# A change to a kernel

A Trainium2 kernel in raw Bass. Each change is traced through the code before it is run; then its result is given, and at the end why.

## The inputs

From the reference program:

~~~python
kernel_name = 'mk_adj_ffn_d2_adj_r2_599d93'
~~~

The reference program's inputs, by name, type and shape:

~~~text
x: float32 [64, 128, 128]
adj: int32 [128, 128]
L0_gnn_W: float32 [8, 128, 16]
L0_gnn_a_src: float32 [8, 16]
L0_gnn_a_dst: float32 [8, 16]
L0_gnn_beta_tilde: float32 []
L0_gnn_W_out: float32 [128, 128]
L0_ffn_W_fx: float32 [512, 128]
L0_ffn_b_fx: float32 [512]
L0_ffn_W_x: float32 [512, 128]
L0_ffn_b_x: float32 [512]
L0_ffn_W_slice: float32 [64, 64]
L0_ffn_b_slice: float32 [64]
L0_ffn_temperature: float32 [1, 8, 1, 1]
L0_ffn_hy_in_w: float32 [1168, 512]
L0_ffn_hy_conv_w: float32 [640, 3]
L0_ffn_hy_conv_b: float32 [640]
L0_ffn_hy_dt_bias: float32 [8]
L0_ffn_hy_A_log: float32 [8]
L0_ffn_hy_D: float32 [8]
L0_ffn_hy_fcD_w: float32 [8, 512]
L0_ffn_hy_norm_w: float32 [512]
L0_ffn_hy_out_w: float32 [512, 512]
L0_ffn_out_w: float32 [128, 512]
L0_ffn_out_b: float32 [128]
L1_gnn_W: float32 [128, 128]
L1_gnn_a: float32 [256, 1]
L1_ffn_router_w: float32 [8, 128]
L1_ffn_w1: float32 [8, 341, 128]
L1_ffn_w2: float32 [8, 128, 341]
L1_ffn_w3: float32 [8, 341, 128]
~~~

## The kernel

This version passes the check below. Parts that the changes do not touch are left out, as marked.

~~~python
from contextlib import ExitStack
import concourse.bass as bass
from concourse import mybir
F32 = mybir.dt.float32
BF16 = mybir.dt.bfloat16
I32 = mybir.dt.int32
ALU = mybir.AluOpType
ACT = mybir.ActivationFunctionType
AX = mybir.AxisListType
ds = bass.ds
P = 128
H0, DH = 8, 16
HF, PF = 8, 64
G = 64
# ... lines 15 to 17 left out
KC = DI // P
E8, HID = 8, 341
HCH = [128, 128, 85]
GB = 8
# ... lines 22 to 26 left out
    last = max(lag for lag, _ in stages)
# ... lines 28 to 64 left out
        PS = root.enter_context(nc.psum_tensor("PS", [P, 8, 512], F32))
# ... lines 66 to 117 left out
def ln_vector(C, dve, s_var, s_std):
# ... lines 119 to 133 left out
    dve.reciprocal(RS, std)
    dve.drain()
def ln_scalar(C, act, s_var, s_std):
    B = C["B"]
    act.wait_ge(s_var, 1)
    act.activation(C["LT6"][:, 2 * B:3 * B], C["LT6"][:, B:2 * B], ACT.Sqrt).then_inc(s_std, 1)
def normalise(C, dve, dst, b):
    return dve.tensor_scalar(dst, C["xs"](b), C["MU"][:, ds(b, 1)], C["RS"][:, ds(b, 1)], ALU.subtract, ALU.mult)
def project(C, tag, ctx, wcols, load, VS):
    nc, B, NQ, sem, tile, PS = C["nc"], C["B"], C["NQ"], C["sem"], C["tile"], C["PS"]
# ... lines 144 to 148 left out
    with nc.Block() as block:
# ... lines 150 to 161 left out
        def _(act):
            ln_scalar(C, act, s_var, s_std)
            def evac_t(q, r):
                act.wait_ge(s_tr, q + 1)
                wait(act, s_pr, q - 1)
                act.copy(xnT[:, r % 2, :], PS[:, r % 2, :]).then_inc(s_xnT, 1)
            def evac_p(q, r):
                act.wait_ge(s_pr, q + 1)
                act.copy(VS[:, ds(q * 4 * wcols, 4 * wcols)].rearrange("p (k n) -> p k n", k=2),
# ... lines 171 to 191 left out
    nc, B, NQ, sem, tile, PS = C["nc"], C["B"], C["NQ"], C["sem"], C["tile"], C["PS"]
# ... lines 193 to 263 left out
def gnn0(C):
    nc, io, B, NQ, sem, tile, PS = C["nc"], C["io"], C["B"], C["NQ"], C["sem"], C["tile"], C["PS"]
    IDF = C["IDF"]
    WC = P + 2 * H0
    with ExitStack() as ctx:
# ... lines 269 to 345 left out
        with ExitStack() as c2:
# ... lines 347 to 358 left out
            with nc.Block() as block:
# ... lines 360 to 422 left out
                def _(dve):
# ... lines 424 to 433 left out
                    def norm(b, r):
# ... lines 435 to 437 left out
                        dve.reciprocal(rec[:, r % 2, :], o[:, :, DH])
# ... lines 439 to 449 left out
                def _(act):
                    def copy_a(b, r):
                        act.wait_ge(s_av, b + 1)
                        wait(act, s_bk, b - 1)
                        act.copy(AV[:, r % 2, :], PS[:, 4, 0:2 * P]).then_inc(s_ac, 1)
                    def copy_t(b, r):
                        act.wait_ge(s_ht, b + 1)
                        wait(act, s_y, b - 1)
                        act.copy(hnT[:, r % 2, :], PS[:, 6, 0:P]).then_inc(s_hc, 1)
# ... lines 459 to 468 left out
def ffn0(C):
    nc, io, B, sem, tile, PS = C["nc"], C["io"], C["B"], C["sem"], C["tile"], C["PS"]
# ... lines 471 to 473 left out
    NT = GB // 2
    N = GB * G
    with ExitStack() as ctx:
# ... lines 477 to 494 left out
        ON1 = T("ON1", [P, 1])
# ... lines 496 to 508 left out
        with ExitStack() as c2, nc.Block() as block:
# ... lines 510 to 553 left out
            def _(dve):
# ... lines 555 to 557 left out
                dve.memset(ON1[:, :], 1.0)
# ... lines 559 to 561 left out
                dve.reciprocal(rt[:, :], rt[:, :])
# ... lines 563 to 589 left out
                for f, hi, lo in ((Win, winh, winl), (Who, whoh, whol)):
                    dve.tensor_copy(hi[:, :, :], f)
                    dve.drain()
                    dve.tensor_tensor(lo[:, :, :], f, hi[:, :, :], ALU.subtract)
# ... lines 594 to 617 left out
        stl = T("stl", [P, KC, N], BF16)
        zs = T("zs", [P, KC, N])
# ... lines 620 to 622 left out
        dv = T("dv", [P, 3, NT * 16])
        dtA = T("dtA", [P, NT * 16])
        xd = T("xd", [P, NT * 8])
        Rf = T("Rf", [P, 2, N])
        Dec = T("Dec", [P, N])
        CBl = T("CBl", [P, NT, G])
        CBu = T("CBu", [P, NT, G])
        Wl = T("Wl", [P, N])
        Wu = T("Wu", [P, N])
        XX = T("XX", [P, 3, N])
        R8 = T("R8", [P, GB])
        UU = T("UU", [P, 2, DI])
        ygh, ygl, sq, otT = sth, stl, cx, cx
        (s_xn, s_tr, s_xnT, s_lg, s_nm, s_mt, s_mT, s_lm, s_E, s_sw, s_T, s_swt, s_swT, s_Tn, s_Tt, s_TT, s_rt, s_R,
         s_st, s_sth, s_stl, s_z, s_tz, s_zs, s_u, s_c0, s_c1, s_tc, s_cx, s_dt, s_v, s_sp, s_dv, s_Rf, s_seg, s_Dec,
         s_cb, s_CB, s_W, s_Wp, s_xt, s_xd, s_xdv, s_XX, s_Y, s_yg, s_ygh, s_ygl, s_sq, s_sqs, s_ss, s_ms, s_sd, s_R8, s_ot,
         s_otT, s_U, s_UU, s_UV, s_o, s_X, s_null) = (sem("b2_" + x) for x in
                      ("xn tr xnT lg nm mt mT lm E sw T swt swT Tn Tt TT rt R st sth stl z tz zs u c0 c1 tc cx dt v sp "
                       "dv Rf seg Dec cb CB W Wp xt xd xdv XX Y yg ygh ygl sq sqs ss ms sd R8 ot otT U UU UV o X null").split())
        POINTS = 4 * GB + 4
        def groups(eng, front, back):
            for k in range(POINTS):
                front(0, k, 0)
            if NG == 1:
                back(0, 0, False)
                return
            back(0, 0, True)
            mid = NG - 2
            if mid >= 2:
                with eng.Fori(0, mid // 2) as q:
                    back(q * 2 + 1, 1, True)
                    back(q * 2 + 2, 0, True)
            if mid % 2:
                back(NG - 2, (NG - 2) % 2, True)
            back(NG - 1, (NG - 1) % 2, False)
        def pair_cols(a, t):
            return a[:, :, t * P:(t + 1) * P]
        with nc.Block() as block:
            @block.tensor
            def _(pe):
                def front(g, k, par):
                    j, p = k // 4, k % 4
                    b = g * GB + j
                    if p == 0 and j < GB:
                        pe.wait_ge(s_xn, b + 1)
                        wait(pe, s_mT, b)
                        pe.transpose(PS[:, 4, 0:P], xn[:, j % 2, 0:P], IDF[:, :]).then_inc(s_tr, 1)
                    if p == 1:
                        if j < GB:
                            pe.wait_ge(s_xnT, b + 1)
                            wait(pe, s_E, b)
                            pe.matmul(PS[:, 5, :], xnT[:, :], WXS[:, :], start=True, stop=False)
                            pe.matmul(PS[:, 5, :], ONB[:, :], LBP[:, :], start=False, stop=True).then_inc(s_lg, 1)
                        if j >= 1:
                            wait(pe, s_sw, b)
                            wait(pe, s_Tn, b - 1)
                            wait(pe, s_TT, b - 1)
                            for c in range(KC):
                                o = PS[:, 6, c * 129:(c + 1) * 129] if c < 3 else PS[:, 4, 256:256 + 129]
                                last = pe.matmul(o, sw[:, (j - 1) % 2, c * P:(c + 1) * P], xn[:, (j - 1) % 2, :],
                                                 start=True, stop=True)
                            last.then_inc(s_T, 1)
                            for c in range(KC):
                                last = pe.transpose(PS[:, 7, c * P:(c + 1) * P], sw[:, (j - 1) % 2, c * P:(c + 1) * P],
                                                    IDF[:, :])
                            last.then_inc(s_swt, 1)
                    if p == 2 and j < GB:
                        pe.wait_ge(s_nm, b + 1)
                        wait(pe, s_Tn, b)
                        pe.transpose(PS[0:8, 4, 0:P // 2].bitcast(BF16), nm[:, :], IDB[:, :]).then_inc(s_mt, 1)
                    if p == 3:
                        if j < GB:
                            pe.wait_ge(s_mT, b + 1)
                            pe.matmul(PS[:, 5, :], mT[:, :], SELH[:, :], start=False, stop=True,
                                      skip_group_check=True).then_inc(s_lm, 1)
                        if j >= 1:
                            wait(pe, s_Tn, b)
                            wait(pe, s_swT, b)
                            for c in range(KC):
                                last = pe.transpose(PS[:, 7, c * P:(c + 1) * P], Tn[:, c * P:(c + 1) * P], IDF[:, :])
                            last.then_inc(s_Tt, 1)
                def back(g, par, more):
                    pts = [0]
                    def point():
# ... lines 707 to 714 stand in the diff
                        if s is not None:
                            last.then_inc(s, 1)
                        return last
                    wait(pe, s_X, g * GB)
                    pe.sem_inc(s_null, 1)
                    pe.transpose(PS[0:32, 2, 0:64], RT[0:64, :], IDF[0:64, 0:64])
                    pe.transpose(PS[0:32, 3, 0:64], RT[64:128, :], IDF[64:128, 64:128]).then_inc(s_rt, 1)
                    wait(pe, s_TT, g * GB + GB)
                    wait(pe, s_UU, g * GB)
                    wait(pe, s_UV, g * GB)
                    def tokens(c):
                        for h2 in range(2):
                            h = 2 * c + h2
                            pe.matmul(PS[64 * h2:64 * h2 + 64, c, :], WfxT[:, h * 64:h * 64 + 64],
                                      TT[:, :, h * G:(h + 1) * G], start=True, stop=False)
                    def bias(c):
                        pe.matmul(PS[:, c, :], BFX[:, c * P:(c + 1) * P], R[:, :], start=False,
                                  stop=True).then_inc(s_st, 1)
                    tokens(0)
                    tokens(1)
                    pe.wait_ge(s_R, g + 1)
                    bias(0)
                    bias(1)
                    point()
                    for c in (2, 3):
                        tokens(c)
# ... lines 741 to 755 stand in the diff
                        q = slice(t * P, (t + 1) * P)
# ... lines 757 to 769 stand in the diff
                        last = pe.matmul(PS[64 * (j % 2):64 * (j % 2) + 64, 3, (j // 2) * G:(j // 2 + 1) * G],
                                         cB[:, 0, j * G:(j + 1) * G], cB[:, 1, j * G:(j + 1) * G], start=True, stop=True)
                    last.then_inc(s_cb, 1)
                    point()
                    for t in range(NT):
                        n = g * NT + t
                        pe.wait_ge(s_Rf, n + 1)
                        wait(pe, s_Dec, n)
                        pe.matmul(PS[:, 0, :], UF[:, :], Rf[:, 0, :], start=True, stop=False)
                        pe.matmul(PS[:, 0, :], UB[:, :], Rf[:, 1, :], start=False, stop=True).then_inc(s_seg, 1)
                        wait(pe, s_XX, n)
                        pe.wait_ge(s_v, g + 1)
                        for c in range(KC):
                            last = pe.transpose(PS[:, 1, c * P:(c + 1) * P], cx[:, c, t * P:(t + 1) * P], IDF[:, :])
                        last.then_inc(s_xt, 1)
                        point()
                        pe.wait_ge(s_XX, n + 1)
                        pe.wait_ge(s_W, n + 1)
                        pe.wait_ge(s_Wp, n + 1)
                        if t == 0:
                            pe.wait_ge(s_CB, g + 1)
                        for r in range(2):
                            wait(pe, s_yg, (n - 1) * 2 + r + 1)
                            q = slice(64 * r, 64 * r + 64)
                            for c in range(KC):
                                col = c * G
                                pe.matmul(PS[:, 2 + r, col:col + G], XX[q, 2, c * P:(c + 1) * P],
                                          IDF[q, 64 * r:64 * r + 64], start=True, stop=False)
                                for h2 in range(2):
                                    h = 2 * c + h2
                                    o = PS[64 * h2:64 * h2 + 64, 2 + r, col:col + G]
                                    pe.matmul(o, XX[q, 0, h * 64:(h + 1) * 64], Wl[q, h * G:(h + 1) * G],
                                              start=False, stop=False)
                                    last = pe.matmul(o, XX[q, 1, h * 64:(h + 1) * 64], Wu[q, h * G:(h + 1) * G],
                                                     start=False, stop=True)
# ... lines 805 to 820 stand in the diff
                               lambda k: whol[:, k, m * P:(m + 1) * P], lambda k: ygh[:, k, :],
                               lambda k: ygl[:, k, :], s_ot)
                        point()
                    pe.wait_ge(s_otT, g * 4 + 4)
                    for j in range(GB + 1):
                        if j < GB:
                            b = g * GB + j
                            wait(pe, s_UU, b)
                            wait(pe, s_UV, b)
                            pe.sem_inc(s_null, 1)
                            for h2 in range(2):
                                q = slice(64 * h2, 64 * h2 + 64)
                                for c in range(KC):
                                    last = pe.matmul(PS[q, h2, c * P:(c + 1) * P], otT[q, c, j * G:(j + 1) * G],
                                                     WoT2[q, c * P:(c + 1) * P], start=True, stop=True)
                            last.then_inc(s_U, 1)
                            point()
                        if j >= 1:
                            b = g * GB + j - 1
                            pe.wait_ge(s_UU, b + 1)
                            pe.wait_ge(s_UV, b + 1)
                            wait(pe, s_X, b - 1)
                            o = PS[:, 2 + (j - 1) % 2, 0:P]
                            pe.matmul(o, ONB[:, :], OBP[:, :], start=True, stop=False)
                            for c in range(KC):
                                last = pe.matmul(o, swT[:, par, j - 1, c * P:(c + 1) * P],
                                                 UU[:, (j - 1) % 2, c * P:(c + 1) * P], start=False, stop=(c == KC - 1))
                            last.then_inc(s_o, 1)
                    assert pts[0] >= POINTS
                groups(pe, front, back)
            @block.vector
            def _(dve):
                dve.memset(xn[:, :, P:P + 1], 1.0)
                dve.memset(CBl[:, :, :], 0.0)
                dve.memset(CBu[:, :, :], 0.0)
                dve.drain()
                def norm(g, j):
                    b = g * GB + j
                    wait(dve, s_T, b - 1)
                    normalise(C, dve, xn[:, j % 2, 0:P], b).then_inc(s_xn, 1)
                def front(g, k, par):
                    j, p = k // 4, k % 4
                    b = g * GB + j
                    if p == 0:
                        if j == 0:
                            norm(g, 0)
                        if j >= 1:
                            i = (j - 1) % 2
                            wait(dve, s_E, b)
                            e3 = E[:, :].rearrange("p (h g) -> p h g", g=G)
                            dve.tensor_reduce(Z[:, :], e3, AX.X, ALU.add)
                            dve.drain()
                            dve.reciprocal(rZ[:, :], Z[:, :])
                            dve.drain()
                            wait(dve, s_swt, b - 2)
                            dve.tensor_tensor(sw[:, i, :].rearrange("p (h g) -> p h g", g=G), e3,
                                              rZ[:, :].unsqueeze(2).broadcast_to([P, HF, G]), ALU.mult).then_inc(s_sw, 1)
                    if p == 1 and j < GB:
                        dve.wait_ge(s_lg, b + 1)
                        wait(dve, s_mt, b)
                        dve.tensor_reduce(nm[:, :], PS[:, 5, :].rearrange("p (h g) -> p h g", g=G),
                                          AX.X, ALU.max, negate=True).then_inc(s_nm, 1)
                    if p == 2 and j >= 1:
                        wait(dve, s_T, b)
                        t3 = PS[:, 6, 0:387].rearrange("p (c n) -> p c n", n=129)
                        dve.tensor_copy(sn[:, 0:3], t3[:, :, P])
                        dve.tensor_copy(sn[:, 3:4], PS[:, 4, 256 + P:257 + P])
                        dve.drain()
                        dve.tensor_scalar(rs[:, :], sn[:, :], 1e-5, None, ALU.add)
                        dve.drain()
                        dve.reciprocal(rs[:, :], rs[:, :])
                        dve.drain()
                        wait(dve, s_Tt, b - 1)
                        dve.tensor_tensor(Tn[:, 0:384].rearrange("p (c n) -> p c n", n=P), t3[:, :, 0:P],
                                          rs[:, 0:3].unsqueeze(2).broadcast_to([P, 3, P]), ALU.mult)
                        dve.tensor_scalar(Tn[:, 384:512], PS[:, 4, 256:256 + P], rs[:, 3:4], None, ALU.mult)
                        if j == 1:
                            wait(dve, s_rt, g)
                        dve.tensor_tensor(RT[:, (j - 1) * KC:j * KC], sn[:, :], rs[:, :], ALU.mult)
                        dve.drain().then_inc(s_Tn, 1)
                    if p == 3 and j < GB - 1:
                        norm(g, j + 1)
                def back(g, par, more):
                    pts = [0]
                    def point():
                        if more and pts[0] < POINTS:
                            front(g + 1, pts[0], 1 - par)
                        pts[0] += 1
# ... lines 909 to 915 left out
                    def token_low(c):
                        dve.wait_ge(s_sth, g * 4 + c + 1)
                        dve.tensor_tensor(stl[:, c, :], PS[:, c, :], sth[:, c, :], ALU.subtract).then_inc(s_stl, 1)
                    token_low(0)
                    token_low(1)
                    point()
                    token_low(2)
                    token_low(3)
                    point()
                    def gate(m):
                        dve.wait_ge(s_tz, g * 4 + m + 1)
                        dve.scalar_tensor_tensor(zs[:, m, :], tn[:, m % 2, :], 1.0, PS[:, m, :], ALU.add, ALU.mult)\
                           .then_inc(s_zs, 1)
                    def taps(m):
                        dve.wait_ge(s_c0, g * 5 + m + 1)
                        u = PS[:, m % 4, :].rearrange("p (b l) -> p b l", l=G)
                        dst = (cx[:, m, :] if m < KC else Dec[:, :]).rearrange("p (b l) -> p b l", l=G)
                        dve.scalar_tensor_tensor(dst[:, :, 1:], u[:, :, 0:G - 1], cw[:, 3 * m + 1:3 * m + 2],
                                                 dst[:, :, 1:], ALU.mult, ALU.add)
                        dve.drain()
                        dve.scalar_tensor_tensor(dst[:, :, 2:], u[:, :, 0:G - 2], cw[:, 3 * m:3 * m + 1],
                                                 dst[:, :, 2:], ALU.mult, ALU.add)
                        dve.drain().then_inc(s_c1, 1)
                    def silu(m):
                        dve.wait_ge(s_tc, g * 5 + m + 1)
                        if m < KC:
                            dve.scalar_tensor_tensor(cx[:, m, :], tn[:, m % 2, :], 1.0, cx[:, m, :], ALU.add, ALU.mult)\
                               .then_inc(s_cx, 1)
                        else:
                            for i in range(2):
                                q = slice(64 * i, 64 * i + 64)
                                last = dve.scalar_tensor_tensor(cB[:, i, :], tn[q, m % 2, :], 1.0, Dec[q, :],
                                                                ALU.add, ALU.mult)
                            dve.drain().then_inc(s_cx, 1)
                    for m in range(4):
                        point()
                        gate(m)
                    for m in range(5):
                        point()
                        taps(m)
                        if m >= 1:
                            silu(m - 1)
                    silu(4)
                    dve.wait_ge(s_dt, g + 1)
                    wait(dve, s_Rf, g * NT)
                    v, e, l = dv[:, 0, :], dv[:, 1, :], dv[:, 2, :]
                    v3 = v.rearrange("p (t h) -> p t h", h=16)
                    dve.tensor_tensor(v3, PS[:, 1, 0:NT * 16].rearrange("p (t h) -> p t h", h=16),
                                      dtb[:, :].unsqueeze(1).broadcast_to([P, NT, 16]), ALU.add)
                    dve.drain().then_inc(s_v, 1)
                    dve.scalar_tensor_tensor(e, v, -1.0, v, ALU.mult, ALU.max)
                    dve.drain().then_inc(s_dv, 1)
                    dve.wait_ge(s_sp, g + 1)
                    dve.scalar_tensor_tensor(v, v, 0.0, l, ALU.max, ALU.add)
                    dve.drain()
                    dve.tensor_tensor(dtA[:, :].rearrange("p (t h) -> p t h", h=16), v3,
                                      nA[:, :].unsqueeze(1).broadcast_to([P, NT, 16]), ALU.mult)
                    dve.drain().then_inc(s_dv, 1)
                    dve.wait_ge(s_xd, g + 1)
                    dve.tensor_tensor(xd[:, :].rearrange("p (t h) -> p t h", h=8),
                                      PS[:, 2, 0:NT * 8].rearrange("p (t h) -> p t h", h=8),
                                      Dp[:, :].unsqueeze(1).broadcast_to([P, NT, 8]), ALU.add)
                    point()
                    dve.wait_ge(s_cb, g + 1)
                    wait(dve, s_Wp, g * NT)
                    cbp = PS[:, 3, 0:NT * G].rearrange("p (t l) -> p t l", l=G)
                    dve.tensor_tensor(CBl[:, :, 1:], cbp[:, :, 0:G - 1],
                                      LTM[:, 1:].unsqueeze(1).broadcast_to([P, NT, G - 1]), ALU.mult)
                    dve.tensor_tensor(CBu[:, :, 0:G - 1], cbp[:, :, 1:],
                                      UTM[:, 0:G - 1].unsqueeze(1).broadcast_to([P, NT, G - 1]), ALU.mult)
                    dve.drain().then_inc(s_CB, 1)
                    point()
                    for t in range(NT):
                        n = g * NT + t
                        dve.wait_ge(s_xt, n + 1)
                        wait(dve, s_Y, n * 2)
                        x3 = PS[:, 1, :].rearrange("p (h c) -> p h c", c=64)
                        for i, s in enumerate((v[:, t * 16:t * 16 + 8], v[:, t * 16 + 8:t * 16 + 16],
                                               xd[:, t * 8:t * 8 + 8])):
                            last = dve.tensor_tensor(XX[:, i, :].rearrange("p (h c) -> p h c", c=64), x3,
                                                     s.unsqueeze(2).broadcast_to([P, 8, 64]), ALU.mult)
                        last.then_inc(s_XX, 1)
                        dve.wait_ge(s_Dec, n + 1)
                        dve.tensor_tensor(Wl[:, :].rearrange("p (h l) -> p h l", l=G),
                                          Dec[:, :].rearrange("p (h l) -> p h l", l=G),
                                          CBl[:, t, :].unsqueeze(1).broadcast_to([P, 8, G]), ALU.mult).then_inc(s_W, 1)
                        point()
                        point()
                        for r in range(2):
                            dve.wait_ge(s_Y, n * 2 + r + 1)
                            z4 = zs[:, :, (2 * t + r) * G:(2 * t + r + 1) * G]
                            dve.tensor_tensor(z4, PS[:, 2 + r, 0:256].rearrange("p (c l) -> p c l", l=G), z4,
# ... lines 1008 to 1025 stand in the diff
                            dve.wait_ge(s_U, b + 1)
                            wait(dve, s_o, b - 1)
                            dve.tensor_scalar(UU[64:128, j % 2, :], PS[64:128, 1, :], R8[64:128, j:j + 1],
                                              None, ALU.mult).then_inc(s_UV, 1)
                            point()
                        if j >= 1:
                            b = g * GB + j - 1
                            dve.wait_ge(s_o, b + 1)
                            dve.tensor_tensor(C["xs"](b), PS[:, 2 + (j - 1) % 2, 0:P], C["xs"](b), ALU.add).then_inc(s_X, 1)
                            dve.drain()
                            dve.bn_stats(C["ST"][:, ds(b * 6, 6)], C["xs"](b))
                groups(dve, front, back)
            @block.gpsimd
            def _(pool):
                def back(g):
                    for t in range(NT):
                        n = g * NT + t
                        if t == 0:
                            pool.wait_ge(s_dv, g * 2 + 2)
                        wait(pool, s_seg, n)
                        for d, M in enumerate((LTM, UTM)):
                            last = pool.tensor_tensor(
                                Rf[:, d, :].rearrange("p (h l) -> p h l", l=G),
                                dtA[:, t * 16 + 8 * d:t * 16 + 8 * d + 8].unsqueeze(2).broadcast_to([P, 8, G]),
                                M[:, :].unsqueeze(1).broadcast_to([P, 8, G]), ALU.mult)
                        pool.drain().then_inc(s_Rf, 1)
                        if t == 0:
                            pool.wait_ge(s_CB, g + 1)
                        pool.wait_ge(s_Dec, n + 1)
                        wait(pool, s_Y, n * 2)
                        pool.tensor_tensor(Wu[:, :].rearrange("p (h l) -> p h l", l=G),
                                           Dec[:, :].rearrange("p (h l) -> p h l", l=G),
                                           CBu[:, t, :].unsqueeze(1).broadcast_to([P, 8, G]), ALU.mult).then_inc(s_Wp, 1)
                        if t >= 1:
                            low(n - 1, t - 1)
                    low(g * NT + NT - 1, NT - 1)
                def low(n, t):
                    pool.wait_ge(s_ygh, n + 1)
                    pool.tensor_tensor(pair_cols(ygl, t), pair_cols(zs, t), pair_cols(ygh, t),
                                       ALU.subtract).then_inc(s_ygl, 1)
                    pool.wait_ge(s_sq, n + 1)
                    s4 = pair_cols(sq, t)
                    pool.tensor_tensor(s4[:, 0:2, :], s4[:, 0:2, :], s4[:, 2:4, :], ALU.add)
                    pool.drain()
                    pool.tensor_tensor(s4[:, 0, :], s4[:, 0, :], s4[:, 1, :], ALU.add).then_inc(s_sqs, 1)
                back(0)
                if NG > 1:
                    with pool.Fori(1, NG) as g:
                        back(g)
            @block.scalar
            def _(act):
                def front(g, k, par):
                    j, p = k // 4, k % 4
                    b = g * GB + j
                    if p == 0 and j < GB:
                        act.wait_ge(s_tr, b + 1)
                        wait(act, s_lg, b)
                        act.copy(xnT[:, :], PS[:, 4, 0:P]).then_inc(s_xnT, 1)
                    if p == 1 and j >= 1:
                        wait(act, s_swt, b)
                        if j == 1:
                            wait(act, s_o, (g - 1) * GB)
                        act.copy(swT[:, par, j - 1, :], PS[:, 7, :]).then_inc(s_swT, 1)
                    if p == 2 and j < GB:
                        act.wait_ge(s_mt, b + 1)
                        wait(act, s_lm, b)
                        act.copy(mT[:, :], PS[0:8, 4, 0:P // 2].bitcast(BF16)).then_inc(s_mT, 1)
                    if p == 3:
                        if j < GB:
                            act.wait_ge(s_lm, b + 1)
                            wait(act, s_sw, b)
                            act.activation(E[:, :], PS[:, 5, :], ACT.Exp).then_inc(s_E, 1)
                        if j >= 1:
                            wait(act, s_Tt, b)
                            if j == 1:
                                wait(act, s_st, g * 4)
                            act.copy(TT[:, j - 1, :], PS[:, 7, :]).then_inc(s_TT, 1)
                def back(g, par, more):
                    pts = [0]
                    def point():
                        if more and pts[0] < POINTS:
                            front(g + 1, pts[0], 1 - par)
                        pts[0] += 1
                    for c in range(KC):
                        act.wait_ge(s_st, g * 4 + c + 1)
                        wait(act, s_ot, g * 4)
                        act.copy(sth[:, c, :], PS[:, c, :]).then_inc(s_sth, 1)
                        if c % 2:
                            point()
                    for m in range(KC):
                        act.wait_ge(s_z, g * 4 + m + 1)
                        if m < 2:
                            wait(act, s_cx, g * 5)
                        else:
                            wait(act, s_zs, g * 4 + m - 1)
                        act.activation(tn[:, m % 2, :], PS[:, m, :], ACT.Tanh).then_inc(s_tz, 1)
                        point()
                    def tap(m):
                        act.wait_ge(s_u, g * 5 + m + 1)
                        if m < KC:
                            wait(act, s_U, g * GB)
                        else:
                            wait(act, s_W, g * NT)
                            wait(act, s_Wp, g * NT)
                        act.activation(cx[:, m, :] if m < KC else Dec[:, :], PS[:, m % 4, :], ACT.Identity,
                                       bias=cb[:, m:m + 1], scale=cw[:, 3 * m + 2:3 * m + 3]).then_inc(s_c0, 1)
                    def tanh(m):
                        act.wait_ge(s_c1, g * 5 + m + 1)
                        if m < 2:
                            act.wait_ge(s_zs, g * 4 + m + 3)
                        else:
                            wait(act, s_cx, g * 5 + m - 1)
                        act.activation(tn[:, m % 2, :], cx[:, m, :] if m < KC else Dec[:, :], ACT.Tanh).then_inc(s_tc, 1)
                    for m in range(5):
                        tap(m)
                        if m >= 1:
                            tanh(m - 1)
                        point()
                    tanh(4)
                    act.wait_ge(s_dv, g * 2 + 1)
                    act.activation(dv[:, 1, :], dv[:, 1, :], ACT.Exp, scale=-1.0)
                    act.drain()
                    act.activation(dv[:, 2, :], dv[:, 1, :], ACT.Ln, bias=1.0).then_inc(s_sp, 1)
                    point()
                    point()
                    for t in range(NT):
                        n = g * NT + t
                        act.wait_ge(s_seg, n + 1)
# ... lines 1154 to 1168 stand in the diff
                    for j in range(GB):
                        b = g * GB + j
                        act.wait_ge(s_U, b + 1)
                        if j == 0:
                            act.wait_ge(s_R8, g + 1)
                        wait(act, s_o, b - 1)
                        act.mul(UU[0:64, j % 2, :], PS[0:64, 0, :], R8[0:64, j:j + 1]).then_inc(s_UU, 1)
                        point()
                groups(act, front, back)
def gnn1(C):
    nc, io, B, NQ, sem, tile, PS = C["nc"], C["io"], C["B"], C["NQ"], C["sem"], C["tile"], C["PS"]
    IDF = C["IDF"]
    WC = P + 2
    with ExitStack() as ctx:
        VS = tile(ctx, "c_VS", [P, B * WC])
        V3 = VS[:, :].rearrange("p (b w) -> p b w", w=WC)
        cf = tile(ctx, "c_cf", [P, B])
        bf = tile(ctx, "c_bf", [P, B])
        KT = tile(ctx, "c_KT", [P, NQ * P], BF16)
        sel = tile(ctx, "c_sel", [P, 4 * P], BF16)
        MT = tile(ctx, "c_MT", [P, P])
        adj = tile(ctx, "c_adj", [P, P], I32)
        mf = tile(ctx, "c_mf", [P, P])
        av = tile(ctx, "c_av", [P, 2 * P])
        tmp = tile(ctx, "c_tmp", [P, P])
        WT = tile(ctx, "c_WT", [P, P])
        s_wd, s_m3, s_mt, s_mc, s_wt, s_sl = (sem("c_" + x) for x in ("wd", "m3", "mt", "mc", "wt", "sl"))
        class Load:
            count, zcount = 16, 1
            def __call__(self, block, W, s_w, s_wz):
                self.W, self.s_w, self.s_wz = W, s_w, s_wz
                @block.sync
                def _(sp):
                    sp.dma_start(W[:, 0:P], io["cW"]).then_inc(s_w, 16)
                    sp.dma_start(av[:, :], io["ca"].partition_broadcast(P)).then_inc(s_wd, 16)
                    sp.dma_start(adj[:, :], io["adj"]).then_inc(s_wd, 16)
                    sp.dma_start(sel[:, :], io["c_sel"][:, 0:4 * P]).then_inc(s_sl, 16)
                    sp.wait_ge(s_sl, 16)
            def vector(self, dve):
                dve.wait_ge(self.s_w, 16)
                dve.wait_ge(s_wd, 32)
                for k in range(2):
                    dve.tensor_tensor(tmp[:, :], self.W[:, 0:P], av[:, k * P:(k + 1) * P], ALU.mult)
                    dve.drain()
                    dve.tensor_reduce(self.W[:, P + k:P + k + 1], tmp[:, :], AX.X, ALU.add)
                    dve.drain()
                dve.sem_inc(self.s_wz, 1)
                dve.tensor_copy(mf[:, :], adj[:, :])
                dve.drain()
                dve.tensor_scalar(mf[:, :], mf[:, :], 0.0, None, ALU.is_gt)
        project(C, "c_", ctx, WC, Load(), VS)
        with nc.Block() as block:
            @block.tensor
            def _(pe):
                pe.transpose(PS[:, 0, 0:P], mf[:, :], IDF[:, :]).then_inc(s_mt, 1)
            @block.vector
            def _(dve):
                dve.wait_ge(s_mt, 1)
                dve.tensor_copy(MT[:, :], PS[:, 0, 0:P])
        with ExitStack() as c2:
            factors(C, "c_", c2, V3[:, :, P:P + 1], V3[:, :, P + 1:P + 2], 1, cf[:, :], bf[:, :], KT)
        with ExitStack() as c2:
            W1 = P + 1
            VX = tile(c2, "c_VX", [P, 2, 4 * W1])
            PT = tile(c2, "c_PT", [P, 2, 4 * P])
            rec = tile(c2, "c_rec", [P, 2, 4])
            ex = tile(c2, "c_ex", [P, 2, 4 * P])
            pos = tile(c2, "c_pos", [P, 2, 4 * P])
            s_vx, s_K, s_pt, s_av, s_rc, s_ex, s_res = (
                sem("c2_" + x) for x in ("vx", "K", "pt", "av", "rc", "ex", "res"))
            def sums(r):
                return PS[:, 2 + 2 * (r % 2):4 + 2 * (r % 2), 0:2 * W1].rearrange("p k (j w) -> p k j w", w=W1)
            with nc.Block() as block:
                @block.gpsimd
                def _(pool):
                    def values(q, r):
                        wait(pool, s_av, q - 1)
                        vx = VX[:, r % 2, :].rearrange("p (j w) -> p j w", w=W1)
                        v = VS[:, ds(q * 4 * WC, 4 * WC)].rearrange("p (j w) -> p j w", w=WC)
                        bb = bf[:, ds(q * 4, 4)]
                        pool.tensor_tensor(vx[:, :, 0:P], v[:, :, 0:P], bb.unsqueeze(2).broadcast_to([P, 4, P]),
# ... lines 1250 to 1272 left out
                def _(dve):
# ... lines 1274 to 1281 left out
                    def recip(q, r):
                        dve.wait_ge(s_av, q + 1)
                        wait(dve, s_ex, q - 1)
                        dve.reciprocal(rec[:, r % 2, :].rearrange("p (k j) -> p k j", j=2),
# ... lines 1286 to 1298 left out
                def _(act):
                    def parts(q, r):
                        act.wait_ge(s_rc, q + 1)
                        wait(act, s_res, q - 1)
                        for j in range(4):
                            h, o = sums(r)[:, j // 2, j % 2, 0:P], slice(j * P, (j + 1) * P)
# ... lines 1305 to 1308 left out
def moe(C, out):
    nc, io, B, sem, tile, PS = C["nc"], C["io"], C["B"], C["sem"], C["tile"], C["PS"]
# ... lines 1311 to 1313 left out
    with ExitStack() as ctx:
# ... lines 1315 to 1320 left out
        with ExitStack() as c2:
# ... lines 1322 to 1344 left out
            with nc.Block() as block:
                @block.vector
                def _(dve):
# ... lines 1348 to 1364 left out
                    dve.reciprocal(mm[:, :], mm[:, :])
# ... lines 1366 to 1385 left out
                    dve.reciprocal(mm[:, :], mm[:, :])
# ... lines 1387 to 1419 left out
        with nc.Block() as block:
            @block.tensor
            def _(pe):
# ... lines 1423 to 1428 left out
                def up(g, e, gp):
                    for k in range(3):
                        i = e * 3 + k
                        w = HCH[k]
                        cols = slice(e * HID + 128 * k, e * HID + 128 * k + w)
# ... lines 1434 to 1442 left out
                def down(n, e):
# ... lines 1444 to 1446 left out
                    for t in range(4):
                        o = PS[:, 6, t * P:(t + 1) * P]
                        q = slice(t * P, (t + 1) * P)
                        for k in range(3):
                            w = HCH[k]
                            wc = slice((e * 3 + k) * P, (e * 3 + k + 1) * P)
# ... lines 1453 to 1470 left out
            def _(dve):
# ... lines 1472 to 1498 left out
                def body(g, end):
                    first = isinstance(g, int) and g == 0
                    for e in range(E8):
# ... lines 1502 to 1506 left out
                        elif not first:
# ... lines 1508 to 1533 left out
            def _(act):
# ... lines 1535 to 1540 left out
                def high(g, i):
# ... lines 1542 to 1547 left out
                    act.copy(hh[0:w, e % 2, i % 3, :], hf[0:w, i % 3, :]).then_inc(s_hh, 1)
                def body(g, end):
                    first = isinstance(g, int) and g == 0
                    for i in range(NU):
# ... lines 1552 to 1554 left out
                        elif not first:
# ... lines 1556 to 1635 left out
~~~

## The check

Each version is built for the chip and then run in the instruction-level simulator with its race detector on. The run must end, and the outputs must be finite and agree with the reference within bounds. A version can fail by a data race, a semaphore race, a deadlock, NaN or inf, wrong values, a read of memory that it has not written, or a refusal by the build. The simulator fills memory that was never written with NaN and refuses most reads of bytes that still belong to an earlier tile. The race detector takes semaphore waits and drains, with what follows from them, as order. Queue order serves between TensorE's matmuls and transposes, except in the row-tile case below; on another engine it does not order a compute instruction's write after an earlier compute instruction's read, whatever the distance. It also counts as data races, when nothing orders them, two engines on one PSUM bank and 32-partition quadrant, reads included; two matmuls from different row tiles of one tiling mode into one bank and quadrant; and two Pool instructions in which different Q7 cores both read or both write the same 16 partitions, the cores being counted from each operand's start partition. A wait on an engine's compute instruction covers its earlier compute instructions. Most reads of SBUF or PSUM bytes last written under another tensor's name are refused, padding included.

## Change 1, to the kernel above

~~~diff
--- before.py
+++ after.py
@@ -707,8 +707,10 @@
                         if more and pts[0] < POINTS:
                             front(g + 1, pts[0], 1 - par)
                         pts[0] += 1
-                    def split3(o, wh_, wl_, xh_, xl_, s, n=KC):
+                    def split3(o, wh_, wl_, xh_, xl_, s, n=KC, arrive=None):
                         for k in range(n):
+                            if arrive is not None:
+                                pe.wait_ge(s_stl, arrive + k + 1)
                             pe.matmul(o, wh_(k), xh_(k), start=(k == 0), stop=False)
                             pe.matmul(o, wh_(k), xl_(k), start=False, stop=False)
                             last = pe.matmul(o, wl_(k), xh_(k), start=False, stop=(k == n - 1))
@@ -741,15 +743,13 @@
                         bias(c)
                     point()
                     for m in range(9):
-                        if m < 4:
-                            pe.wait_ge(s_stl, g * 4 + 4)
-                        elif m < 8:
+                        if 4 <= m < 8:
                             wait(pe, s_zs, g * 4 + m - 3)
-                        else:
+                        elif m == 8:
                             pe.wait_ge(s_c1, g * 5 + 1)
                         split3(PS[:, m % 4, :], lambda k: winh[:, k, m * P:(m + 1) * P],
                                lambda k: winl[:, k, m * P:(m + 1) * P], lambda k: sth[:, k, :],
-                               lambda k: stl[:, k, :], s_z if m < 4 else s_u)
+                               lambda k: stl[:, k, :], s_z if m < 4 else s_u, arrive=g * 4 if m == 0 else None)
                         point()
                     pe.wait_ge(s_c1, g * 5 + 2)
                     for t in range(NT):
@@ -757,13 +757,13 @@
                         last = split3(PS[:, 1, t * 16:(t + 1) * 16], lambda k: sth[:, k, q], lambda k: stl[:, k, q],
                                       lambda k: winh[:, k, 1152:1168], lambda k: winl[:, k, 1152:1168], None)
                     last.then_inc(s_dt, 1)
+                    point()
                     pe.wait_ge(s_cx, g * 5 + 4)
                     for t in range(NT):
                         for k in range(KC):
                             last = pe.matmul(PS[:, 2, t * 8:(t + 1) * 8], cx[:, k, t * P:(t + 1) * P],
                                              fcT[:, k * 8:(k + 1) * 8], start=(k == 0), stop=(k == KC - 1))
                     last.then_inc(s_xd, 1)
-                    point()
                     pe.wait_ge(s_cx, g * 5 + 5)
                     pe.sem_inc(s_null, 1)
                     for j in range(GB):
@@ -805,16 +805,17 @@
                             last.then_inc(s_Y, 1)
                             point()
                         point()
-                    pe.wait_ge(s_sqs, g * NT + NT)
-                    for w in range(-1, GB):
-                        lo, hi = max(w, 0), min(w + 2, GB)
-                        q = slice(64 * (lo - w), 64 * (hi - w))
-                        last = pe.matmul(PS[q, 0, w + 1:w + 2], sq[:, 0, lo * G:hi * G], ON1[:, :],
-                                         start=True, stop=True)
-                    last.then_inc(s_ss, 1)
                     wait(pe, s_ygl, g * NT + NT)
                     for i in range(KC):
                         m = (i + 1) % KC
+                        if i == 2:
+                            pe.wait_ge(s_sqs, g * NT + NT)
+                            for w in range(-1, GB):
+                                lo, hi = max(w, 0), min(w + 2, GB)
+                                q = slice(64 * (lo - w), 64 * (hi - w))
+                                last = pe.matmul(PS[q, 0, w + 1:w + 2], sq[:, 0, lo * G:hi * G], ON1[:, :],
+                                                 start=True, stop=True)
+                            last.then_inc(s_ss, 1)
                         if m == 0:
                             pe.wait_ge(s_ms, g + 1)
                         split3(PS[:, m, :], lambda k: whoh[:, k, m * P:(m + 1) * P],
@@ -1008,18 +1009,19 @@
                                               ALU.mult).then_inc(s_yg, 1)
                         point()
                         point()
+                    point()
+                    point()
                     dve.wait_ge(s_ss, g + 1)
                     wait(dve, s_UU, g * GB)
                     for h2 in range(2):
                         q = slice(64 * h2, 64 * h2 + 64)
                         dve.tensor_scalar(R8[q, :], PS[q, 0, 1 - h2:1 - h2 + GB], 1.0 / DI, 1e-5, ALU.mult, ALU.add)
                     dve.drain().then_inc(s_ms, 1)
-                    for i in range(KC):
-                        point()
-                        if i == 0:
-                            dve.wait_ge(s_sd, g + 1)
-                            dve.reciprocal(R8[:, :], R8[:, :])
-                            dve.drain().then_inc(s_R8, 1)
+                    point()
+                    dve.wait_ge(s_sd, g + 1)
+                    dve.reciprocal(R8[:, :], R8[:, :])
+                    dve.drain().then_inc(s_R8, 1)
+                    point()
                     for j in range(GB + 1):
                         if j < GB:
                             b = g * GB + j
@@ -1154,15 +1156,19 @@
                         wait(act, s_W, n)
                         wait(act, s_Wp, n)
                         act.activation(Dec[:, :], PS[:, 0, :], ACT.Exp).then_inc(s_Dec, 1)
-                        for r in range(4):
+                        first = 2 if t == NT - 1 else 4
+                        for r in range(first):
                             point()
                         act.wait_ge(s_yg, n * 2 + 2)
+                        act.copy(pair_cols(ygh, t), pair_cols(zs, t)).then_inc(s_ygh, 1)
                         act.activation(pair_cols(sq, t), pair_cols(zs, t), ACT.Square).then_inc(s_sq, 1)
-                        act.copy(pair_cols(ygh, t), pair_cols(zs, t)).then_inc(s_ygh, 1)
-                    act.wait_ge(s_ms, g + 1)
-                    act.activation(R8[:, :], R8[:, :], ACT.Sqrt).then_inc(s_sd, 1)
+                        for r in range(first, 4):
+                            point()
                     for i in range(KC):
                         m = (i + 1) % KC
+                        if i == 2:
+                            act.wait_ge(s_ms, g + 1)
+                            act.activation(R8[:, :], R8[:, :], ACT.Sqrt).then_inc(s_sd, 1)
                         act.wait_ge(s_ot, g * 4 + i + 1)
                         act.copy(otT[:, m, :], PS[:, m, :]).then_inc(s_otT, 1)
                         point()
~~~

### Trace

1. Hunks in order.
 - `split3` gains `arrive`, with a per-k wait on `s_stl`.
 - The z/u loop drops its wait for `s_stl` at `g * 4 + 4`, and m == 0 passes `arrive=g * 4`. This touches banks 0 to 3, sth and stl.
 - PE `point()` 11 moves ahead of the `s_xd` matmuls.
 - The PE wait on `s_sqs` and the ss matmuls (bank 0, sq, ON1, `s_ss`) move from before the ot loop to its trip i == 2.
 - DVE: the R8 mean, `s_ms`, `s_sd` and `s_R8` move among points 29 to 32.
 - ACT: `ygh` is copied before the Square. The last pair takes two points before and two after. The Sqrt moves to i == 2 of the otT loop, past the first two otT copies.

2. `arrive`, first trip, g = 0: the waits are `s_stl` >= 1, 2, 3, 4 for k = 0..3. The k = 0 matmul starts bank 0, which `token_low(0)` read. Does anything else still read bank 0? ACT's sth copy of bank 0 precedes `s_sth` 1, which `token_low(0)` waits for, so `s_stl` >= 1 covers both readers. Each matmul k reads only `sth[:, k, :]` and `stl[:, k, :]`, both covered by k + 1. `arrive=0` passes the `is not None` test. For m = 1 the k = 3 wait has already been passed, giving `s_stl` >= 4 before banks 1 to 3 are started. m = 4..7 keep the `s_zs` wait and m = 8 keeps the `s_c1` wait. This closes.

3. Point counts. PE: 2, then 9 (2 to 10), one at 11, one at 12, four per t (13 to 28), four in the ot loop (29 to 32), then the j loop. DVE: 2, 4, 5, 1, 1, then 16 to reach 28, then 29, 30, 31, 32. ACT: 2, 4, 5, 2, then 16, since 2 + 2 and 4 + 0 both give four, then 29 to 32. The numbering agrees on all three engines.

4. PE point 11 before the xd matmuls: front k = 11 is p == 3, j = 2. It waits on `s_mT`, `s_Tn`, `s_swT` and touches banks 5 and 7. Could it be stuck behind xd? DVE runs its front 10 before taps(4) and its front 11 after `s_xd`. ACT's front 10 comes before `tanh(4)`. What PE's front 11 needs (`s_Tn` 2 from DVE front 10, `s_mT` from ACT front 10, `s_swT` from ACT front 9) is issued by points up to 10, before DVE's wait for `s_xd`. No cycle appears.

5. Deadlock around the tail. PE: ot i = 0, point 29, i = 1, point 30, then ss, ot i = 2, point 31, wait `s_ms`, ot i = 3. DVE: 29, 30, wait `s_ss`, `s_ms`, 31, wait `s_sd`. ACT: otT for i = 0, 29, i = 1, 30, wait `s_ms`, Sqrt, `s_sd`. PE sends `s_ss` after point 30, DVE answers after its point 30, and ACT and PE consume the answer afterwards. The chain has no backward edge. In the last pair, ACT holds only points 25 and 26 before `s_yg`, and DVE has issued its points 25 and 26 before its yg work, so that end also advances.

6. Banks in the moved ss block. It writes bank 0 columns 0..8 after banks 1 and 2 hold ot results. The former user of bank 0 is ACT's Exp into Dec, and `s_W` >= n + 1 followed it on DVE. R8's read of bank 0 ends at `s_ms`, which PE awaits before m == 0. Banks 2 and 3 were read by DVE for `s_yg`; `s_ygl` >= NT implies `s_ygh`, which follows ACT's `s_yg` wait. Bank 1 was freed by `s_XX`. The banks are clean.

7. ACT's swap: ygh first, then sq. Pool's `low` waits on `s_ygh` for the subtraction and on `s_sq` explicitly before the adds, so the adds do not depend on the old order.

8. The removed wait. `pe.wait_ge(s_sqs, g * NT + NT)` used to stand before every ot matmul, so `s_ot` >= 1 implied that Pool had finished all its sq adds. What now stands there is only `wait(pe, s_ygl, g * NT + NT)`. Is anything protected by the old implication? The aliasing line is `ygh, ygl, sq, otT = sth, stl, cx, cx`: sq and otT are the same bytes.

9. Run the last pair, t = 3, g = 0. Pool in `low(3, 3)` subtracts into ygl and increments `s_ygl` to 4. Only then does it wait for `s_sq` >= 4 and run `s4[:, 0:2, :] = s4[:, 0:2, :] + s4[:, 2:4, :]`, a drain, and `s4[:, 0, :] + s4[:, 1, :]`, which increments `s_sqs` to 4. All of these touch cx columns 384..511.

10. PE meanwhile passes `s_ygl` >= 4, runs the ot i = 0 matmuls into bank 1 and raises `s_ot` to 1. It reaches the `s_sqs` wait only at i == 2. ACT at i = 0 waits for `s_ot` >= 1 and executes `act.copy(otT[:, 1, :], PS[:, 1, :])`, writing cx chunk 1 across all 512 columns. At i = 1 it writes `otT[:, 2, :]`.

11. Does any other line order these? Pool reads and writes chunk 1 and reads chunk 2 after its `s_ygl` increment, so `s_ygl` covers none of the adds. ACT waits on `s_seg`, `s_W`, `s_Wp`, `s_yg`, `s_ot` and the front semaphores. Pool's increments are `s_Rf`, `s_Wp`, `s_ygl` and `s_sqs`; of these only `s_sqs` follows the t = 3 adds. Its waiters in the printed code are PE alone, at i == 2. ACT's first wait that inherits it is `s_ms` at its own i == 2, after both copies. The fronts carry no Pool semaphore, and in the last group `more` is False, so they add nothing.

12. So ACT's write of chunk 1 and Pool's accesses to chunk 1 at columns 384..511 are unordered, and likewise ACT's write of chunk 2 and Pool's read of it. The Trainium skill's overview says engines run in parallel and synchronise only through semaphores, so the time taken by the ot matmuls gives no order. Chunk 3 (i = 2) is safe through `s_ms`, and chunk 0 (i = 3) through `s_ms` too.

13. Another place is the Sqrt on R8 at ACT i == 2 after `s_ms`, with DVE's reciprocal waiting on `s_sd`. Outside DVE, the first reader of the reciprocal's result, `act.mul`, waits on `s_R8`. This holds.

14. Weighing: the two unordered pairs of step 12 exist in every group, whatever the timing, so a detector working from semaphore order should report them. Wrong values would come only if the copy actually overtook the adds. No deadlock was found. The forecast is a data race between ACT's otT copy and Pool's sq additions.

Verdict before the run: it fails with a data race (chance of passing: 4 in 100).

### Result

The version failed with a data race.

~~~text
RaceCondition: Single-core race (core 0)
WRITE(t_b_cx) without proper synchronization with prior op READ(t_b_cx) which is Pool instruction #286, but this WRITE is only synchronized with Pool instructions through #284.
Prior Instruction I-7778 :  PL TensorTensor out=[dt.float32@t_b_cx_set+384:[[2048, 128], [1, 128]]] in=[dt.float32@t_b_cx_set+384:[[2048, 128], [1, 128]], dt.float32@t_b_cx_set+896:[[2048, 128], [1, 128]]] op=AluOpType.add  update:S[b2_sqs]++1
Current Instruction I-8132 : ACT TensorCopy wait:S[b2_ot]>=1 out=[dt.float32@t_b_cx_set+512:[[2048, 128], [1, 512]]] in=[dt.float32@PS_set+512:[[4096, 128], [1, 512]]]  update:S[b2_otT]++1
~~~

## Trying a fix

Steps 8 to 12 found it: I-8132 is ACT's chunk 1 `otT` copy, waiting on `s_ot` alone; I-7778 is Pool's second add, reading `t_b_cx` from 896. Moving PE's `s_sqs` wait exposed it; ACT needs that wait itself, ahead of both early copies, leaving PE's delay intact.

~~~diff
--- before.py
+++ after.py
@@ -1165,4 +1165,5 @@
                         for r in range(first, 4):
                             point()
+                    act.wait_ge(s_sqs, g * NT + NT)
                     for i in range(KC):
                         m = (i + 1) % KC
~~~

`s_sqs` at `g * NT + NT` follows every Pool add of the group, so all four `otT` copies come after them. Pool's last `low` needs only `s_ygh` and `s_sq`, both raised earlier by ACT, so no cycle forms. The next group's `s_sqs` increments need a later `s_ygh` and thus follow this wait. A second fault in the moved points or the `arrive` waits remains possible, but none was found. Chance of passing: 91 in 100.

The patched version passed the check.

The run confirms that ACT's own wait ends the race and that the moved points and `arrive` waits pass with it; no run tested those hunks alone, and the patched version was not run on a chip. The patch cures the fault. It gives up the overlap of Pool's last additions with the first two `otT` copies. PE could instead wait for `s_sqs` before its first output matmul, leaving the ss matmuls at `i == 2`; that form was not run.

## Why change 1 failed

The rule is on the Trainium skill's page "Trainium Architecture — The Big Picture": engines run in parallel and synchronise only through semaphores. Before the change, PE's `s_sqs` wait stood ahead of the first output matmul, so ACT inherited Pool's additions through `s_ot`. A chip could take the copy before the additions and corrupt `sq` or `otT`; this was not run on a chip.

The trace in hindsight. The cause was right. Steps 8 to 11 decided it, and step 10 named the exact copy. One number is false. Step 4 says "`s_Tn` 2 from DVE front 10", but the xd matmuls stand in `back`, which calls `front(g + 1, ...)`; with g = 0, b = 8 + 2 = 10, so the value is 10. The no-cycle conclusion does not change.

The second pair, in step 12, was ACT's chunk 2 copy against Pool's first addition. The message does not name it. The wait before the `otT` loop precedes that copy too, so the patched version lacks the fault. The patched version's pass also bears out the no-deadlock finding of steps 4 and 5 in the check.

To carry over. When a semaphore wait is moved later on one engine, check every other engine that inherited it through that engine's own increments, above all where two names such as `sq` and `otT` share bytes.
